# Zeroing work moved between engines: a DRAM block of zeros as the source of the clearing DMAs, the late part of `UT` cleared by ScalarE, clears spread between the look-up loads, and new look and flag units

A Trainium2 kernel in raw Bass, reviewed for correctness before it was run.

## The reference

~~~python
import numpy as np
import jax
import jax.numpy as jnp
def _softmax(x, axis=-1):
    return jax.nn.softmax(x, axis=axis)
def _gelu(x):
    return jax.nn.gelu(x, approximate=True)
def _silu(x):
    return jax.nn.silu(x)
def _sigmoid(x):
    return jax.nn.sigmoid(x)
def _layernorm(x, axis=-1, eps=1e-05):
    m = jnp.mean(x, axis=axis, keepdims=True)
    v = jnp.var(x, axis=axis, keepdims=True)
    return (x - m) / jnp.sqrt(v + eps)
def _scatter_add(tgt, idx, src, axis=0):
    return tgt.at[idx].add(src)
def _segment_sum(src, seg, n):
    return jax.ops.segment_sum(src, seg, n)
kernel_name = 'mk_gnn_resnorm_d1_gnn_r32_838e1e'
def setup_inputs(seed: int=0):
    np.random.seed(seed)
    _w = jnp.asarray
    def _rec_inputs():
        import jax
        import jax.numpy as jnp
        _gk = jax.random.key(seed)
        x = -0.0008691 + 1 * jax.random.normal(jax.random.fold_in(_gk, 1), (50000, 128), jnp.float32)
        src = jax.random.randint(jax.random.fold_in(_gk, 2), (25000,), 0, 50000, jnp.int32)
        dst = jnp.minimum((50000 * jax.random.uniform(jax.random.fold_in(_gk, 3), (25000,)) ** 2.0).astype(jnp.int32), 49999)
        _o = jnp.argsort(dst, stable=True)
        src = src[_o]
        dst = dst[_o]
        edge_attr_16 = -0.000191324 + 0.999809 * jax.random.normal(jax.random.fold_in(_gk, 11), (25000, 16), jnp.float32)
        return (x, src, dst, edge_attr_16)
    x, src, dst, edge_attr_16 = _rec_inputs()
    def _L0_gnn_setup():
        import jax, jax.numpy as jnp
        import numpy as np
        N_NODES = 10000
        N_EDGES = 10000
        IN_CH = 128
        LAYER = 128
        EDGE_DIM = 16
        def _edge_conv(x, src, dst, edge_attr, W, b, denom):
            msg = jnp.concatenate([x[src], edge_attr], axis=1) @ W + b
            s = jax.ops.segment_sum(msg, dst, num_segments=x.shape[0])
            return s / denom[:, None]
        key = jax.random.key(seed)
        ks = jax.random.split(key, 12)
        def w(k, shp):
            fan_in = shp[0]
            return jax.random.normal(k, shp, dtype=jnp.float32) / jnp.sqrt(jnp.float32(fan_in))
        return {'x': jax.random.normal(ks[0], (N_NODES, IN_CH), dtype=jnp.float32), 'edge_attr': jax.random.normal(ks[1], (N_EDGES, EDGE_DIM), dtype=jnp.float32), 'edge_index': jax.random.randint(ks[2], (2, N_EDGES), 0, N_NODES, dtype=jnp.int32), 'W0': w(ks[3], (IN_CH + EDGE_DIM, LAYER)), 'b0': jnp.zeros((LAYER,), jnp.float32), 'W1': w(ks[4], (LAYER + EDGE_DIM, LAYER)), 'b1': jnp.zeros((LAYER,), jnp.float32), 'W2': w(ks[5], (2 * LAYER + EDGE_DIM, LAYER)), 'b2': jnp.zeros((LAYER,), jnp.float32), 'W3': w(ks[6], (3 * LAYER + EDGE_DIM, LAYER)), 'b3': jnp.zeros((LAYER,), jnp.float32)}
    _L0_gnn_all = _L0_gnn_setup()
    _L0_gnn_in = {k: v for k, v in _L0_gnn_all.items() if k in ('W0', 'b0', 'W1', 'b1', 'W2', 'b2', 'W3', 'b3')}
    del _L0_gnn_all
    return {'x': x, 'src': src, 'dst': dst, 'edge_attr_16': edge_attr_16, 'L0_gnn_W0': _L0_gnn_in['W0'], 'L0_gnn_b0': _L0_gnn_in['b0'], 'L0_gnn_W1': _L0_gnn_in['W1'], 'L0_gnn_b1': _L0_gnn_in['b1'], 'L0_gnn_W2': _L0_gnn_in['W2'], 'L0_gnn_b2': _L0_gnn_in['b2'], 'L0_gnn_W3': _L0_gnn_in['W3'], 'L0_gnn_b3': _L0_gnn_in['b3']}
def reference(x, src, dst, edge_attr_16, L0_gnn_W0, L0_gnn_b0, L0_gnn_W1, L0_gnn_b1, L0_gnn_W2, L0_gnn_b2, L0_gnn_W3, L0_gnn_b3):
    import jax
    import jax.numpy as jnp
    def _L0_gnn_ref(x, edge_attr, edge_index, W0, b0, W1, b1, W2, b2, W3, b3):
        import jax, jax.numpy as jnp
        import numpy as np
        N_NODES = 10000
        N_EDGES = 10000
        IN_CH = 128
        LAYER = 128
        EDGE_DIM = 16
        def _edge_conv(x, src, dst, edge_attr, W, b, denom):
            msg = jnp.concatenate([x[src], edge_attr], axis=1) @ W + b
            s = jax.ops.segment_sum(msg, dst, num_segments=x.shape[0])
            return s / denom[:, None]
        src, dst = (edge_index[0], edge_index[1])
        counts = jax.ops.segment_sum(jnp.ones((src.shape[0],), x.dtype), dst, num_segments=x.shape[0])
        denom = jnp.maximum(counts, 1.0)
        h = _edge_conv(x, src, dst, edge_attr, W0, b0, denom)
        outputs = [h]
        for W, b in ((W1, b1), (W2, b2), (W3, b3)):
            cat = jnp.concatenate(outputs, axis=1)
            z = _edge_conv(cat, src, dst, edge_attr, W, b, denom)
            outputs.append(z)
        return outputs[-1]
    edge_index = jnp.stack([src, dst])
    x = _layernorm(x + _L0_gnn_ref(x, edge_attr_16, edge_index, L0_gnn_W0, L0_gnn_b0, L0_gnn_W1, L0_gnn_b1, L0_gnn_W2, L0_gnn_b2, L0_gnn_W3, L0_gnn_b3), axis=-1)
    return x
_drawn_inputs = setup_inputs
def setup_inputs(seed=0):
    import zlib
    import numpy as np
    out = dict(_drawn_inputs(seed))
    spreads = {'L0_gnn_b0': (0.0, 0.415),
     'L0_gnn_b1': (0.0, 0.477),
     'L0_gnn_b2': (0.0, 0.525),
     'L0_gnn_b3': (0.0, 0.1)}
    factors = {}
    for name, (base, spread) in spreads.items():
        noise = np.random.default_rng([zlib.crc32(name.encode()), seed]).standard_normal(out[name].shape)
        drawn = base * np.exp(spread * noise) if base else spread * noise
        out[name] = jnp.asarray(drawn.astype(out[name].dtype))
    for name, factor in factors.items():
        out[name] = (out[name] * factor).astype(out[name].dtype)
    return out
~~~

## The kernel before

This version passed the check below.

Parts that the change does not touch are left out, as marked.

~~~python
import concourse.bass as bass
from concourse import mybir
from concourse.alu_op_type import AluOpType as ALU
from contextlib import ExitStack
P = 128
N, D, E, DE = 50000, 128, 25000, 16
T = (E + P - 1) // P
HALF = 7
BODY = 2 * HALF
IT = T // BODY
CT = 200
CG = 4
CW = CG * P
CIT = CT // (2 * CG)
NSEG = CT * P
WIN = 512
HI = (N + P - 1) // P
EW = DE + 4
EP = 3 * DE + 4
ES64 = 64
UNITS = T // HALF
EQ = 4
NQ = UNITS // EQ
WORDS = 49
FRONT = 3
XBANKS = ((0, 3), (3, 6), (6, HALF))
BLOCKS = ((0, 0), (0, 1), (0, 2), (1, 0), (1, 1), (2, 0))
EK = DE + 1
ES = len(BLOCKS) * EK
LR = 13
LCH = N // (P * LR)
LREST = N - LCH * LR * P
RING = 4
ZRING = 2
RUNITS = (0, 60, 66, 70, 76, 90, 110, 130, 160, CT)
LUNITS = (0, 60, 70, 80, 90, 110, 130, 150, 170, T)
SUNITS = (0, 24, 28, 32, 40, 60, 80, 110, 150, CT)
MUNITS = (0, 20, 24, 28, 40, 60, 88, 120, 152, T)
CUNITS = (0, 10, 12, 14, 16, 18, 20, 22, 24, UNITS)
NU = len(RUNITS) - 1
GS = 12
GN, GPK = CT // 2, 6
RB4 = 4
OHG = 6
PAYS = 2
W1 = D + PAYS
MB = 4
LROUND = (None, 2, 2, 8)
LSTAGE = (None, 7, 7)
LLAST = 4
SLOTS = 18
MARKS_AT, LOOK_AT_G, PACK_AT = 3, 11, 26
VISIT, MARKS_IN_VISIT = 3, 10
RANKS_AT = PACK_AT + 7
MARK_VISITS = HALF * CUNITS[1] // MARKS_IN_VISIT
MRING = 3 * HALF
LROWS = 4
NEEDED = 32768.0
def spread_chunks(n, places):
    return [(2 * i + 1) * places // (2 * n) for i in range(n)]
ROUND_UNITS = (None, SUNITS, SUNITS, RUNITS)
LPLACE = [None] + [spread_chunks(n, u[1] // 2) for n, u in zip(LROUND[1:], ROUND_UNITS[1:])]
LNR = LROUND[1]
WRING = 6
LBASE = (None, 0, LNR + LSTAGE[1], LNR + LSTAGE[1] + LROUND[2] + LSTAGE[2])
SBASE = (None, LNR, LNR + LSTAGE[1] + LROUND[2])
LB = 10
LOOK_UNIT, FLAG_UNIT = 4, 11
SPAN = LR * P
XRUN = 16
XPIECES = -(-N // (P * XRUN))
Z_AT = (4, 8, 18)
PADROW = N + 176
NZ = PADROW + 1024
SCH = T * P // 4
EARLY = 20
CLEARED_UNIT = EARLY * CW // (HALF * P)
EPS = 1e-5
f32, bf16, f16 = mybir.dt.float32, mybir.dt.bfloat16, mybir.dt.float16
i32, u32 = mybir.dt.int32, mybir.dt.uint32
ACT = mybir.ActivationFunctionType
AX = mybir.AxisListType
def nested(e, count, u, end, body):
    if u < end:
        with e.If(count > u):
            body(u)
# ... lines 87 to 102 left out
    def end(self, count):
        assert self.n == self.per, self.n
        self.base, self.n = count * self.per + self.start, 0
def gnn_kernel(nc, x, dst_t, prev_t, src_t, dst_rows, ea, wt, wr, vt, v3, part_of_block, unit_table, out):
    TB = nc.dram_tensor("part_rows", [NSEG + 1, 3 * D], f32).ap()
    TB3 = TB.rearrange("r (f c) -> (r f) c", c=D)
    XZ = nc.dram_tensor("x_and_z_of_nodes", [NZ, 2 * D], f32).ap()
    XZ2 = XZ.rearrange("r (f c) -> (r f) c", c=D)
    XZ3 = XZ.rearrange("r (f c) -> r f c", c=D)
    SEA = nc.dram_tensor("sorted_features", [T * P, DE], f32).ap()
    SLD = nc.dram_tensor("src_low_rows", [T, P], f16).ap()
    LLD = nc.dram_tensor("listed_low_rows", [T, P], f16).ap()
    SDT, SPT, SST = (nc.dram_tensor(f"sorted_{n}_t", [P * (T + 1), 1], i32).ap() for n in ("dst", "prev", "src"))
    with ExitStack() as ctx:
        sb = lambda n, s, d: ctx.enter_context(nc.sbuf_tensor(n, s, d))
        pb = lambda n: ctx.enter_context(nc.psum_tensor(n, [P, 512], f32))
        sem = lambda n: ctx.enter_context(nc.semaphore(n))
        UT = sb("UT", [P, NSEG + 2 * P], f32)
        ECS_ = sb("EC", [P, (CT + 4) * EW], f32)
        EC = ECS_[:, :]
        ECv = EC[:, 0:CT * EW].rearrange("p (c w) -> p c w", w=EW)
        OH = ECS_[:, 0:OHG * 4 * P].rearrange("p (g j w) -> p g j w", g=OHG, j=2)
        G = sb("G", [P, BODY, W1], f32)
        SX = sb("SX", [P, 6 * 4 * D], f32)
        S = SX[:, 0:BODY * P].rearrange("p (j w) -> p j w", w=P)
        listed = lambda a: SX[:, a * CT:(a + 1) * CT]
        LZ = ECS_[:, 0:4 * WRING * D].rearrange("p (j w) -> p j w", w=2 * D)
        US = SX[:, BODY * P:BODY * P + 2 * CW]
        LATE = sb("LATE", [P, CW + 3 * D + 2 * D + 3 * CT], f32)
        ET = LATE[:, 0:CW].bitcast(bf16).rearrange("p (b w) -> p b w", w=CW)
        M = LATE[:, CW:CW + 3 * D]
        WE = LATE[:, CW + 3 * D:CW + 5 * D].bitcast(bf16)
        V6 = LATE[:, CW + 5 * D:CW + 5 * D + 3 * CT].bitcast(bf16).rearrange("p (c w) -> p c w", w=6)
        FAR = US[:, 0:HALF * P].rearrange("p (j w) -> p j w", w=P)
        identx = sb("identx", [P, 2 * P], f32)
        identf = identx[:, 1:P + 1]
        WEM = sb("WEM", [P, 3], f32)
        AC = sb("AC", [P, (CT + HALF + 1) * 6], f32)
        ACv = AC[:, 0:CT * 6].rearrange("p (c w) -> p c w", w=6)
        WEF, WER = AC[:, 0:CW], AC[:, CW:2 * CW]
        ZERO = sb("ZERO", [P, CW], f32)
# ... lines 144 to 184 left out
        AREA = 8584
# ... lines 186 to 197 left out
        TABH, TABL = (listed(13).bitcast(f16)[:, w * CT:(w + 1) * CT] for w in (0, 1))
# ... lines 199 to 235 left out
        RX, RZ = in_counts([1, D]), in_counts([D])
# ... lines 237 to 239 left out
        SA = carve([BODY, P], bf16, 2)
        EBW = carve([2, HALF, 2, EP], bf16, 2)
        at[0] = BODY * P
        EF_START = at[0]
        EF = carve([2, EQ * HALF, DE], f32, 4)
        EB = carve([2, EQ * HALF, EP], bf16, 2)
        WEP = EF.rearrange("p b j w -> p (b j w)")[:, 0:6 * D].bitcast(bf16).rearrange("p (c w) -> p c w", w=4 * D)
        EB_END = at[0]
        LA = carve([2, HALF, P], f16, 2)
        OHW = carve([2, HALF, WORDS + 1], f16, 2)
        WI = carve([5, WORDS], i32, 4)
        WF = carve([3, WORDS], f32, 4)
        TAB = carve([2, WORDS], f16, 2)
        PICKED = LA.rearrange("p b j w -> p (b j w)")[:, 0:2 * 2 * HALF * WORDS].bitcast(f32).rearrange("p (b j w) -> p b j w", b=2, w=WORDS)
        WORD_HOT = OHW[:, :, :, 0:WORDS]
        ZH = ZERO[:, :].bitcast(f16)
        LOOK_AT = at[0]
        SLO = carve([2, HALF * P], f16, 2)
        OS = carve([2, HALF * P], f16, 2)
        LOOK_END = at[0]
        at[0] = LOOK_AT
        SA2 = carve([2, HALF, P], bf16, 2)
        HOT = carve([2, HALF, HALF + 1], bf16, 2)
        V32 = carve([2, HALF, HALF + 1, 6], bf16, 2)
        at[0] = LOOK_END
        ECS = carve([2 * CG, len(BLOCKS), EK], bf16, 2)
        ECR = carve([2 * CG, EK], f32, 4)
        at[0] = LOOK_AT
        SLOF = carve([10 * D + 3 * ES], f32, 4)
        WT, RB, VT = SLOF[:, 0:4 * D], SLOF[:, 4 * D:10 * D], SLOF[:, 10 * D:10 * D + 3 * ES]
        at[0] = 0
        HS3 = carve([2, CG, 4 * D], f32, 4)
        LIST_AT = at[0]
        MLO = carve([MRING, P], f16, 2)
        MHI = carve([MRING, CT], f16, 2)
        assert at[0] <= LOOK_END
        at[0] = LIST_AT
        OSL = carve([3, HALF * P], f16, 2)
        LJUNK = carve([4, CT], bf16, 2)
        assert at[0] <= LOOK_END
        at[0] = LIST_AT
        CLO = carve([2, HALF, P], bf16, 2)
        CHOT = carve([2, HALF, HALF + 1], bf16, 2)
# ... lines 283 to 285 left out
        XL = carve([RING - 1, LR * D], f32, 4)
        XLS = [XL[:, b, :] for b in range(RING - 1)] + [LATE[:, 0:LR * D]]
        ZL = carve([ZRING, LR * D], f32, 4)
# ... lines 289 to 292 left out
        SJUNK = carve([SCH], bf16, 2)
        SBELOW = carve([P], f32, 4)
        SOWN = carve([P], f32, 4)
        SEF = carve([HALF, DE], f32, 4)
        SACC = carve([T * P // SCH + 2], f32, 4)
        SPOS = carve([3, HALF], u32, 4)
        SPART = carve([4], i32, 4)
        SPAY = carve([2, HALF], i32, 4)
        DB = UT[:, 0:T * P]
        SG = [pb("segp0"), pb("segp1")]
        LP = [pb("lp0"), pb("lp1")]
        TP, XB = pb("tp"), pb("xb")
        HP = [pb("hp0"), pb("hp1")]
        PBANK = HP + SG
        XBANK = SG + [XB]
        TPB = [TP[:, :].bitcast(bf16)[:, b * CW:(b + 1) * CW] for b in (0, 1)]
        LPS = [LP[b][:, w * 2 * P:w * 2 * P + CT] for b in (0, 1) for w in (0, 1)]
        LOWS = G[:, :, :].rearrange("p j w -> p (j w)")[:, 0:LROWS * HALF * P // 2].bitcast(f16).rearrange("p (b w) -> p b w", w=HALF * P)
        names = (
            "ld_dst ld_prev ld_src ld_w const dve tick pool_tick  pe_tick tick_sp "
            "flags_in flags_mm order_known ld_bc ld_sort sort_dve rank_ready sorted "
            "prep_done rows_known ut_clear zrow zfill we_ready "
            "far row_built summed "
            "e_split e_built e_mm e_added x_summed src_turned src_copied src_stored ec_ready es_hi es_rest es_mid ecs_full et_mm et_copied "
            "oh_built tab_mm tab_ready os_built hot_words look_mm looked words_in a_built a_mm a_added list_ready "
            "p_mm p_act weights_mm weights_in sc_ready cleared "
            "places_known lows_turned lows_copied lows_stored chunks_ready mk_built mk_mm marked tb_ready lk_built lk_mm found2 c2_hot c2_built c2_mm c2_added "
            "at_ready updated final_ready z_added z_made y_var y_sd y_shift y_normed z_put "
            "ln_stat ln_sd shift_ready act_normed rest_in rest_done rest_out link_ln").split()
        s = {n: sem(n) for n in names}
        two = lambda n: [sem(f"{n}{b}") for b in (0, 1)]
        gat = [sem(f"gathered{j}") for j in range(8)]
        row_here = [None] + [[sem(f"row_here{k}_{j}") for j in range(GS // 2)] for k in (1, 2, 3)]
# ... lines 326 to 333 left out
        block = ctx.enter_context(nc.Block())
        view = lambda t: t.rearrange("(g j p) c -> g p j c", p=P, j=CG)
        trows = view(TB[1:NSEG + 1, :])
        own_row = lambda b, w: UT[:, b * w:b * w + D]
        own_rows = lambda b, n, w: UT[:, b * w:(b + n) * w].rearrange("p (j w) -> p j w", w=w)[:, :, 0:D]
        own_pay = lambda q: UT[:, 0:T * W1].rearrange("p (b w) -> p b w", w=W1)[:, :, D + q]
        RBANK = SG + HP
        LN_ROWS = LCH * SPAN
        xv = x[0:LN_ROWS, :].rearrange("(g p r) c -> g p (r c)", p=P, r=LR)
        zv = XZ3[0:LN_ROWS, 1, :].rearrange("(g p r) c -> g p r c", p=P, r=LR)
        run_rows = lambda t, lo, hi: t[lo:hi, :].rearrange("(a r) c -> a r c", r=XRUN)
        ov = out[0:LN_ROWS, :].rearrange("(g p r) c -> g p (r c)", p=P, r=LR)
        one = lambda ap, g: ap[bass.ds(g, 1)]
        rows4 = lambda ap: ap.rearrange("o p j c -> (o p) j c")
        tile4 = lambda ap: ap.rearrange("p (j c) -> p j c", c=D)
        within = lambda value, most: nc.s_assert_within(value, 0, most, skip_runtime_bounds_check_because="a block or a row within its window, by the masks and the ranks it is packed from")
        def seg_steps(e):
            e.wait_ge(s["ec_ready"], 1)
# ... lines 352 to 355 left out
        UNITS_R, UNITS_L, GROUPS, PAIRS = (1, NU), (2, NU), (4, CT // 2), (5, T // 2)
        UNITS_S, GROUPS_S, UNITS_M, BLOCKS_M = (8, NU), (9, CT // 2), (10, NU), (11, T)
# ... lines 358 to 360 left out
        SCATTERS = HALF * 4 * 16
# ... lines 362 to 365 left out
        def _(e):
# ... lines 367 to 370 left out
            with e.If(bad > 0):
                e.wait_ge(s["ut_clear"], 1)
                e.dma_start(DB.bitcast(i32), dst_rows.partition_broadcast(P)).then_inc(s["ld_bc"], 16)
                e.dma_start(SPT[0:1, :], prev_t[0:1, 0:1]).then_inc(s["ld_bc"], 16)
# ... lines 375 to 384 left out
            e.dma_start(WT, wt).then_inc(s["ld_w"], 16)
            e.dma_start(RB[:, 2 * D:3 * D], wr[:, 0:D]).then_inc(s["ld_w"], 16)
            e.dma_start(RB[:, 4 * D:6 * D], wr[:, D:3 * D]).then_inc(s["ld_w"], 16)
            e.dma_start(VT, vt).then_inc(s["ld_w"], 16)
            e.wait_ge(s["const"], 1)
            e.dma_start(WEF[0:ES, 3 * D:4 * D], v3).then_inc(s["ld_w"], 16)
            e.dma_start(WEM[:, :], part_of_block).then_inc(s["ld_w"], 16)
            e.dma_start(ut_[:, :], unit_table).then_inc(s["ld_w"], 16)
            e.dma_start(TB[0:1, :], ZERO[0:1, 0:3 * D]).then_inc(s["zrow"], 16)
            for b in (0, 1):
                e.sem_inc(st_p[b], 16)
            sea = SEA.rearrange("(q h j p) w -> q p h j w", p=P, j=HALF, h=EQ)
            eaq = ea.rearrange("(q h) p j w -> q p h j w", h=EQ)
            def load_features(q):
                b = q % 2
                rows = EF[:, b, :, :].rearrange("p (h j) w -> p h j w", h=EQ)
                if q >= 2:
                    e.wait_ge(s["e_split"], q - 1)
                e.sem_inc(s["tick_sp"], 1)
                with e.If(bad > 0):
                    for h in range(EQ):
                        e.dma_start(rows[:, h, :, :], sea[q][:, h, :, :]).then_inc(ld_ea[b], 4 * (16 // EQ))
                with e.If(bad < 1):
                    for h in range(EQ):
                        e.dma_start(rows[:, h, :, :], eaq[q][:, h, :, :]).then_inc(ld_ea[b], 4 * (16 // EQ))
            def load_lows(c):
                if c >= 2:
                    e.wait_ge(s["os_built"], c - 1)
                e.dma_start(SLO[:, c % 2, :], SLD[c * HALF:(c + 1) * HALF, :].rearrange("t p -> (t p)").partition_broadcast(P)).then_inc(ld_lo[c % 2], 16)
            piece = lambda p: (p * P * XRUN, min((p + 1) * P * XRUN, N))
            def clear_sums(pieces):
                for p in pieces:
                    lo, hi = piece(p)
                    rows = (hi - lo) // XRUN
                    e.dma_start(run_rows(XZ3[:, 1, :], lo, hi), ZERO[0:rows, 0:D].unsqueeze(1).to_broadcast([rows, XRUN, D])).then_inc(s["cleared"], 16)
            def copy_x(pieces):
                for p in pieces:
                    lo, hi = piece(p)
                    e.dma_start(run_rows(XZ3[:, 0, :], lo, hi), run_rows(x, lo, hi)).then_inc(s["cleared"], 16)
            clear_sums(range(0, Z_AT[0]))
            e.wait_ge(s["src_copied"], 1)
            for w in (0, 1):
                e.dma_start(SLD[w * (T // 2):(w + 1) * (T // 2), :], srct[:, w * P:(w + 1) * P]).then_inc(s["src_stored"], 16)
            e.wait_ge(s["src_stored"], 32)
            e.wait_ge(s["weights_in"], 4)
            for c in (0, 1):
                load_lows(c)
            clear_sums(range(Z_AT[0], Z_AT[1]))
            e.wait_ge(s["we_ready"], 1)
            for q in (0, 1):
                load_features(q)
            clear_sums(range(Z_AT[1], Z_AT[2]))
            for c in range(2, UNITS):
                load_lows(c)
            clear_sums(range(Z_AT[2], XPIECES))
            for q in range(2, NQ):
                load_features(q)
                copy_x(range((q - 2) * XPIECES // (NQ - 2), (q - 1) * XPIECES // (NQ - 2)))
            e.wait_ge(s["prep_done"], 1)
            n_fill = e.value_load(counts[0:1, 0:1], min_val=1, max_val=CIT)
            for i in range(CIT):
                with e.If(n_fill <= i):
                    for g in (i * 2, i * 2 + 1):
                        e.dma_start(trows[g], ZERO[:, 0:3 * D].unsqueeze(1).to_broadcast([P, CG, 3 * D])).then_inc(s["zfill"], 16)
            n_s = seg_steps(e)
            def store_products(g):
                e.wait_ge(s["p_act"], g * 4 + 8)
                e.dma_start(rows4(one(trows, g)), HS3[:, g % 2, :, 0:3 * D]).then_inc(st_p[g % 2], 16)
            def load_listed(c):
                b = c % LROWS
                if c >= LROWS:
                    e.wait_ge(s["lk_built"], c - LROWS + 1)
                e.dma_start(LOWS[:, b, :], LLD[c * HALF:(c + 1) * HALF, :].rearrange("t p -> (t p)").partition_broadcast(P)).then_inc(ld_lows[b], 16)
# ... lines 458 to 495 left out
            e.dma_start(RX[0:LREST, 0, :], x[N - LREST:N, :]).then_inc(s["rest_in"], 16)
            e.dma_start(RZ[0:LREST, :], XZ3[N - LREST:N, 1, :]).then_inc(s["rest_in"], 16)
            def load_chunk(c):
                b = c % RING
# ... lines 500 to 511 left out
        def _(e):
# ... lines 513 to 526 left out
            g.iota(iotah[:, :], [[1, 2 * P]], base=0, channel_multiplier=0, allow_small_or_imprecise_dtypes=True)
            g.iota(steps[:, :], [[2 * CG * P, CIT]], base=0, channel_multiplier=0, allow_small_or_imprecise_dtypes=True)
            g.iota(ti[:, :], [[P, CT]], base=1, channel_multiplier=1)
            g.memset(identx[:, :], 0.0)
# ... lines 531 to 536 left out
            last_node = e.snap(e.to_reg(N - 1))
            last_row = e.snap(e.to_reg(NSEG))
            last_sum = e.snap(e.to_reg(2 * NZ - 1))
            last_part = e.snap(e.to_reg(3 * (NSEG + 1) - 1))
            bad = unsorted(e)
            with e.If(bad > 0):
                with e.Fori(0, 2 * IT) as i:
# ... lines 544 to 546 left out
                    for j in range(HALF):
                        for dst_, rows_, w in ((SEA, SEF[:, j, :], 0), (SDT, SPAY[:, 0, j:j + 1], 1),
                                               (SST, SPAY[:, 1, j:j + 1], 1), (SPT, SPAY[:, 0, j:j + 1], 2)):
                            g.indirect_dma_start(dst_, bass.IndirectOffsetOnAxis(ap=SPOS[:, w, j:j + 1], axis=0), rows_, None,
                                                 bounds_check=last_row, oob_is_err=False).then_inc(s["sorted"], 16)
            e.wait_ge(s["ld_src"], 32)
            for u in range(UNITS):
                for j in range(HALF):
                    c = u * HALF + j
                    slot = c % BODY
                    if j % 2 == 0:
                        e.wait_ge(s["summed"], min(c + 2, u * HALF + HALF))
                    g.indirect_dma_start(G[:, slot, 0:D], None, x, bass.IndirectOffsetOnAxis(ap=srci[:, c:c + 1].bitcast(u32), axis=0),
                                         bounds_check=last_node, oob_is_err=False).then_inc(gat[u % 2 * 4 + j // 2], 16)
            n_s = seg_steps(e)
            e.wait_ge(s["cleared"], 2 * 16 * XPIECES)
            e.wait_ge(s["sc_ready"], 1)
            def scatter_step(i):
                    for b in (0, 1):
                        q = i * 2 + b
                        for j in range(CG):
                            c = q * CG + j
                            e.wait_ge(s["p_act"], c + 5)
                            g.indirect_dma_start(XZ2, bass.IndirectOffsetOnAxis(ap=sum_rows[:, c:c + 1], axis=0), HS3[:, b, j, 3 * D:4 * D], None,
                                                 bounds_check=last_sum, oob_is_err=False).then_inc(scat[b], 16)
            nested(e, n_s, 0, CIT, scatter_step)
            n_e, n_l, n_q, n_s2, n_m, n_b = list_counts(e, (UNITS_R, UNITS_L, PAIRS, UNITS_S, UNITS_M, BLOCKS_M))
            e.wait_ge(s["zrow"], 16)
            n_z = e.value_load(counts[0:1, 6:7], min_val=0, max_val=CIT)
            e.wait_ge(s["zfill"], n_z * 32 + 16)
            e.sem_inc(s["pool_tick"], 1)
            for b in (0, 1):
                e.wait_ge(st_p[b], n_s * 16 + 16)
            e.sem_inc(s["pool_tick"], 1)
            def round_(k, count):
                def unit(u):
                    for n in range(ROUND_UNITS[k][u], ROUND_UNITS[k][u + 1]):
                        if n >= GS:
                            e.wait_ge(group_summed[k], (n - GS) // 2 + 1)
                        g.indirect_dma_start(G[:, n % GS, 0:D], None, TB3, bass.IndirectOffsetOnAxis(ap=take[k][:, n:n + 1], axis=0),
                                             bounds_check=last_part, oob_is_err=False).then_inc(row_here[k][n % GS // 2], 16)
                unit(0)
                nested(e, count, 1, NU, unit)
            def update_rows(k):
# ... lines 591 to 593 left out
                def unit(u):
                    for b in range(MUNITS[u], MUNITS[u + 1]):
                        if b % MB == 0:
                            e.wait_ge(scaled[k], b // MB + 1)
                        g.indirect_dma_start(TB3, bass.IndirectOffsetOnAxis(ap=l2_at[k - 1][:, b:b + 1], axis=0), own_row(b, w), None,
                                             bounds_check=last_part, oob_is_err=False, compute_op=ALU.add).then_inc(s["updated"], 16)
                unit(0)
# ... lines 601 to 603 left out
            def l_units(unit):
                own = lambda u: unit(LUNITS[u] // 2, LUNITS[u + 1] // 2)
                own(0)
                nested(e, n_l, 1, NU, own)
            def gather_final(lo, hi):
                for q in range(lo, hi):
                    r = q % WRING
                    if q >= WRING:
                        e.wait_ge(s["z_added"], q - WRING + 1)
                    for w in (0, 1):
                        b = 2 * q + w
                        g.indirect_dma_start(LZ[:, 2 * r + w, :], None, XZ[0:N, :], bass.IndirectOffsetOnAxis(ap=node_u[:, b:b + 1], axis=0),
                                             bounds_check=last_node, oob_is_err=False).then_inc(final_here[r], 16)
            def last_rows(lo, hi):
                for b in range(2 * lo, 2 * hi):
                    if b % LB == 0:
# ... lines 620 to 638 left out
        def _(e):
# ... lines 640 to 643 left out
            e.wait_ge(s["const"], 1)
            a.copy(UT[:, 0:EARLY * CW].rearrange("p (c w) -> p c w", w=CW), ZERO[:, :].unsqueeze(1).to_broadcast([P, EARLY, CW])).then_inc(s["ut_clear"], 1)
            e.sem_inc(s["p_act"], 4)
            e.wait_ge(s["weights_mm"], 1)
            a.copy(RB[:, 3 * D:4 * D], TP[:, 0:D]).then_inc(s["weights_in"], 1)
            e.wait_ge(s["weights_mm"], 2)
            a.copy(RB[:, 0:2 * D], HP[1][:, 0:2 * D]).then_inc(s["weights_in"], 1)
            e.wait_ge(s["weights_mm"], 3)
            a.copy(M[:, :], TP[:, 0:3 * D]).then_inc(s["weights_in"], 1)
            e.wait_ge(s["weights_mm"], 4)
            a.copy(WEF[0:ES, 0:3 * D], HP[1][0:ES, 0:3 * D]).then_inc(s["weights_in"], 1)
            e.wait_ge(s["rows_known"], 1)
            e.wait_ge(s["ut_clear"], 1)
            def row_ones(u):
                rows = S[:, (u % 2) * HALF:(u % 2 + 1) * HALF, :]
                if u >= 2:
                    e.wait_ge(s["summed"], BODY + (u - 1) * HALF)
# ... lines 661 to 666 left out
                e.wait_ge(s["far"], u + 1)
                for lo, hi in ((0, FRONT), (FRONT, HALF)):
                    a.activation(rows[:, lo:hi, :], FAR[:, lo:hi, :], ACT.Relu, bias=unit1[:, 0:1], scale=-1.0).then_inc(s["row_built"], 1)
            def x_out(u):
                starts = win[u % 2 * HALF:u % 2 * HALF + HALF]
                a.load(starts, s0r[0:1, u * HALF:(u + 1) * HALF])
                for k, (lo, hi) in enumerate(XBANKS):
                    e.wait_ge(s["summed"], BODY + u * HALF + hi)
                    for j in range(lo, hi):
                        c, at_ = u * HALF + j, (j - lo) * P
                        w = a.snap(starts[j], min_val=0, max_val=T * P - 1)
                        first, own = UT[:, bass.ds(w, 1)], XBANK[k][:, at_:at_ + 1]
                        if c:
                            e.wait_ge(s["x_summed"], 2 * c)
                        a.activation(first, own, ACT.Identity, bias=first).then_inc(s["x_summed"], 1)
                        a.copy(UT[:, bass.ds(w + 1, P - 1)], XBANK[k][:, at_ + 1:at_ + P]).then_inc(s["x_summed"], 1)
            row_ones(0)
            for u in range(UNITS):
                if u + 1 < UNITS:
                    row_ones(u + 1)
                if u == CLEARED_UNIT:
                    e.wait_ge(s["ut_clear"], 1 + UNITS)
                x_out(u)
                if u == 0:
                    e.wait_ge(s["src_turned"], 1)
                    a.copy(srct[:, :], HP[0][0:T // 2, 0:2 * P]).then_inc(s["src_copied"], 1)
            n_s = seg_steps(e)
            def edge_cols(g):
                b = g % 2
                e.wait_ge(s["et_mm"], g + 3)
                if g >= 2:
                    e.wait_ge(s["p_mm"], g * 4 + 4)
                a.copy(ET[0:ES, b, :], TPB[b][0:ES, :]).then_inc(s["et_copied"], 1)
            edge_cols(0)
            edge_cols(1)
            def scale_products(g):
                b = g % 2
                e.wait_ge(st_p[b], g // 2 * 16 + 16)
                if g >= 2:
                    e.wait_ge(scat[b], 64 * (g // 2))
                for j in range(CG):
                    e.wait_ge(s["p_mm"], g * 4 + (j + 9))
                    a.activation(HS3[:, b, j, :], PBANK[j][:, :], ACT.Identity, bias=zero1[:, 0:1], scale=inv[:, g * CG + j:g * CG + j + 1]).then_inc(s["p_act"], 1)
            def step(i):
                for g in (2 * i, 2 * i + 1):
# ... lines 712 to 716 left out
            for i in range(SLOTS):
                with e.If(n_s > i):
                    step(i)
                if i == 1:
                    e.wait_ge(s["lows_turned"], 1)
                    a.copy(srct[:, :], XB[0:T // 2, 0:2 * P]).then_inc(s["lows_copied"], 1)
            nested(e, n_s, SLOTS, CIT, step)
            n_l, = list_counts(e, (UNITS_L,))
# ... lines 725 to 737 left out
            REST_AT = SBASE[1] + 2
# ... lines 739 to 768 left out
        def _(e):
# ... lines 770 to 835 left out
            JUNKF = nlo
# ... lines 837 to 887 left out
            two_to_bits(bits_src[:, et], dsti[:, et])
            twice = lambda a: a[:, et].unsqueeze(2).to_broadcast([P, T, 2])
            link(v.tensor_tensor(value_pairs[:, et, :], twice(bits_src), twice(flag), ALU.mult))
            link(v.tensor_scalar(ints[:, et], dsti[:, et], 3, 127, ALU.logical_shift_right, ALU.bitwise_and))
# ... lines 892 to 896 left out
            def spread_pairs(pairs, c, width):
                return pairs[:, c * HALF:(c + 1) * HALF, :].unsqueeze(2).to_broadcast([P, HALF, width // 2, 2])
            def ones_by_pairs(tiles, pairs, c, width):
                places = iotah[:, 0:width].rearrange("p (w t) -> p w t", t=2).unsqueeze(1).to_broadcast([P, HALF, width // 2, 2])
                return v.tensor_tensor(in_twos(tiles), places, spread_pairs(pairs, c, width), ALU.is_equal)
            def word_ones(c):
# ... lines 903 to 909 left out
            def edge_split(i):
                e.wait_ge(s["et_mm"], i * 2 + 2)
                of = ECv[:, i * 2 * CG:(i + 1) * 2 * CG, 0:EK]
                v.tensor_copy(ECS[:, :, 0:3, :], of.unsqueeze(2).to_broadcast([P, 2 * CG, 3, EK])).then_inc(s["es_hi"], 1)
                e.wait_ge(s["es_hi"], i + 1)
                v.tensor_tensor(ECR[:, :, :], of, ECS[:, :, 0, :], ALU.subtract).then_inc(s["es_rest"], 1)
                e.wait_ge(s["es_rest"], i + 1)
                v.tensor_copy(ECS[:, :, 3:5, :], ECR[:, :, :].unsqueeze(2).to_broadcast([P, 2 * CG, 2, EK])).then_inc(s["es_mid"], 1)
                e.wait_ge(s["es_mid"], i + 1)
                v.tensor_tensor(ECS[:, :, 5, :], ECR[:, :, :], ECS[:, :, 3, :], ALU.subtract).then_inc(s["ecs_full"], 1)
            late_clear = lambda c: EARLY * CW + (NSEG + 2 * P - EARLY * CW) * c // UNITS
            def edge_weights():
                e.wait_ge(s["ld_w"], 16 * 7)
                e.wait_ge(s["weights_in"], 4)
                link(v.tensor_copy(WEP[:, 0, :], WEF))
                link(v.tensor_tensor(WER, WEF, WEP[:, 0, :], ALU.subtract))
                link(v.tensor_copy(WEP[:, 1, :], WER))
                link(v.tensor_tensor(WEP[:, 2, :], WER, WEP[:, 1, :], ALU.subtract))
                for q in range(3):
                    link(v.tensor_scalar(WEP[:, q, :], WEP[:, q, :], WEM[:, q:q + 1], None, ALU.mult))
                link(v.tensor_tensor(WEP[:, 0, :], WEP[:, 0, :], WEP[:, 1, :], ALU.add))
                link(v.tensor_tensor(WE[:, :], WEP[:, 0, :], WEP[:, 2, :], ALU.add))
                e.sem_inc(s["we_ready"], 1)
            for c in range(UNITS):
                word_ones(c)
                v.memset(UT[:, late_clear(c):late_clear(c + 1)], 0.0).then_inc(s["ut_clear"], 1)
                if c == 1:
                    edge_weights()
            e.wait_ge(s["tab_mm"], UNITS)
            word, t1, t2, t3, t4 = (WI[:, q, :] for q in range(5))
            link(v.tensor_copy(word, TP[:, 0:WORDS]))
            def ones_in(out, of, a1, a2):
                link(v.tensor_scalar(a1, of, 1, 0x55, ALU.logical_shift_right, ALU.bitwise_and))
                link(v.tensor_tensor(a1, of, a1, ALU.subtract))
                link(v.tensor_scalar(a2, a1, 2, 0x33, ALU.logical_shift_right, ALU.bitwise_and))
# ... lines 945 to 1098 left out
            def list_build(c):
# ... lines 1100 to 1106 left out
                v.tensor_tensor(V32[:, b, :, :, :], V6[:, chunk, :].unsqueeze(2).to_broadcast([P, HALF, HALF + 1, 6]),
                                HOT[:, b, :, :].unsqueeze(3).to_broadcast([P, HALF, HALF + 1, 6]), ALU.mult).then_inc(s["a_built"], 1)
            def list_add(c):
                if c % EQ == 0:
# ... lines 1111 to 1156 left out
            col = lambda q: ut_[:, q * NU:(q + 1) * NU]
            def unit_counts(rows):
                for at_, starts, sizes, total in rows:
                    link(v.scalar_tensor_tensor(out=wlo[:, 0:NU], in0=col(starts), scalar=total, in1=col(sizes), op0=ALU.is_lt, op1=ALU.mult, accum_out=cf[:, 3:4]))
# ... lines 1161 to 1237 left out
            def needed_build(c):
# ... lines 1239 to 1244 left out
                v.tensor_tensor(C48[:, b, :, :, :], V6[:, places_of(c), :].unsqueeze(2).to_broadcast([P, HALF, HALF + 1, 6]),
                                CHOT[:, b, :, :].unsqueeze(3).to_broadcast([P, HALF, HALF + 1, 6]), ALU.mult).then_inc(s["c2_built"], 1)
            def needed_add(c):
                v.load(crows[1:2], list_block2[0:1, c * HALF:c * HALF + 1])
# ... lines 1249 to 1323 left out
            LOOKS = HALF * CUNITS[1] // 2
# ... lines 1325 to 1386 left out
            lnk = Chain(e, s["link_ln"])
            def row_stats(b, rows, cols, src_):
                for r in range(rows):
                    last = v.bn_stats(stat[cols, b, r, :], src_[cols, r * D:(r + 1) * D])
# ... lines 1391 to 1426 left out
            def add_first(k, g, word, n):
# ... lines 1428 to 1431 left out
                if g == 0:
                    v.tensor_copy(UT[:, 0:width], bank[:, 0:width]).then_inc(first_added[k], 1)
                else:
                    e.wait_ge(rest_copied[k], g)
                    to = UT[:, bass.ds(w, width)]
                    v.tensor_tensor(to, to, bank[:, 0:width], ALU.add).then_inc(first_added[k], 1)
                v.tensor_copy(UT[:, bass.ds(w + width, 2 * width)], bank[:, width:3 * width]).then_inc(rest_copied[k], 1)
            LAG = 4
            def round_(k, count, groups):
# ... lines 1441 to 1481 left out
            def scale_rows(k):
                w = W1 if k == 1 else D
                def unit(u):
                    for b in range(MUNITS[u], MUNITS[u + 1], MB):
                        own = own_rows(b, MB, w)
                        v.tensor_tensor(own, own, inv_l2[:, b:b + MB].unsqueeze(2).to_broadcast([P, MB, D]), ALU.mult).then_inc(scaled[k], 1)
                unit(0)
                nested(e, n_m, 1, NU, unit)
# ... lines 1490 to 1519 left out
            def shift_batch(t, n):
# ... lines 1521 to 1523 left out
                v.scalar_tensor_tensor(out=shift_l[:, b, 0:n], in0=dev_l[:, b, 0, 0:n], scalar=-0.5, in1=rs_l[:, b, 0:n], op0=ALU.mult, op1=ALU.mult).then_inc(s["y_shift"], 1)
            def last_rows(lo, hi):
                ts = [(b // LB, min(LB, T - b)) for b in range(2 * lo, 2 * hi, LB)]
                for i, (t, n) in enumerate(ts):
# ... lines 1528 to 1551 left out
        def _(e):
# ... lines 1553 to 1580 left out
            def x_unit(u):
                for k, (lo, hi) in enumerate(XBANKS):
                    if u:
                        e.wait_ge(s["x_summed"], 2 * ((u - 1) * HALF + hi))
                    for j in range(lo, hi):
                        slot, at_ = (u % 2) * HALF + j, (j - lo) * P
# ... lines 1587 to 1591 left out
            def turn_sources():
                e.wait_ge(s["prep_done"], 1)
                for w in (0, 1):
                    last = t.transpose(HP[0][0:T // 2, w * P:(w + 1) * P], src_low[:, w * (T // 2):(w + 1) * (T // 2)], identf)
# ... lines 1596 to 1672 left out
            def products(g, pieces):
                b = g % 2
                e.wait_ge(s["et_copied"], g + 3)
                for j in range(CG):
                    e.wait_ge(s["p_act"], g * 4 + j + 1)
                    c = slice(j * P, (j + 1) * P)
                    t.matmul(PBANK[j][:, :], ET[:, b, c], WE[:, :], start=True, stop=False)
                    t.matmul(PBANK[j][:, 0:3 * D], UT[:, (g * CG + j) * P:(g * CG + j + 1) * P], M[:, :], start=False, stop=True).then_inc(s["p_mm"], 1)
                    if pieces:
                        list_piece(g, j)
# ... lines 1683 to 1732 left out
            LOOKS = HALF * CUNITS[1] // 2
# ... lines 1734 to 1815 left out
def kernel(x, src, dst, edge_attr_16, L0_gnn_W0, L0_gnn_b0, L0_gnn_W1, L0_gnn_b1, L0_gnn_W2, L0_gnn_b2, L0_gnn_W3, L0_gnn_b3):
# ... lines 1817 to 1832 left out
    vt = np.concatenate([np.tile(v.T, (1, len(BLOCKS))) for v in we[:3]], axis=1)
    v3 = np.tile(we[3], (len(BLOCKS), 1))
# ... lines 1835 to 1841 left out
    unit_table = np.tile(table.astype(np.float32), (P, 1))
# ... lines 1843 to 1846 left out
    args = {k: nc.dram_tensor(k + "_in", v.shape, mybir.dt.from_np(v.dtype), kind="ExternalInput").ap() for k, v in arrays.items()}
    out = nc.dram_tensor("out_rows", (N, D), f32, kind="ExternalOutput").ap()
# ... lines 1849 to 1852 left out
~~~

## The change

The change takes zeroing off the critical engines. A small DRAM tensor `ZD` is filled once from `ZERO` and becomes the source for clearing the sums in `XZ` and the unused groups of `TB`. Six of the clearing pieces are cut into quarters and issued one by one between the `load_lows` transfers. ScalarE clears the late columns of `UT` during its first eight units instead of VectorE in its 28 word units, and `LOOK_UNIT` and `FLAG_UNIT` are moved to suit the new timing.

~~~diff
--- before.py
+++ after.py
@@ -64,18 +64,19 @@
 WRING = 6
 LBASE = (None, 0, LNR + LSTAGE[1], LNR + LSTAGE[1] + LROUND[2] + LSTAGE[2])
 SBASE = (None, LNR, LNR + LSTAGE[1] + LROUND[2])
 LB = 10
-LOOK_UNIT, FLAG_UNIT = 4, 11
+LOOK_UNIT, FLAG_UNIT = 7, 13
 SPAN = LR * P
 XRUN = 16
 XPIECES = -(-N // (P * XRUN))
-Z_AT = (4, 8, 18)
+Z_FIRST, Z_LOOKS = 11, 6
+Z_PARTS = 4
 PADROW = N + 176
 NZ = PADROW + 1024
 SCH = T * P // 4
 EARLY = 20
-CLEARED_UNIT = EARLY * CW // (HALF * P)
+CLEARED_UNIT, LATE_W = 8, 488
 EPS = 1e-5
 f32, bf16, f16 = mybir.dt.float32, mybir.dt.bfloat16, mybir.dt.float16
 i32, u32 = mybir.dt.int32, mybir.dt.uint32
 ACT = mybir.ActivationFunctionType
@@ -108,8 +109,9 @@
     TB3 = TB.rearrange("r (f c) -> (r f) c", c=D)
     XZ = nc.dram_tensor("x_and_z_of_nodes", [NZ, 2 * D], f32).ap()
     XZ2 = XZ.rearrange("r (f c) -> (r f) c", c=D)
     XZ3 = XZ.rearrange("r (f c) -> r f c", c=D)
+    ZD = nc.dram_tensor("zero_rows", [P, 3 * D], f32).ap()
     SEA = nc.dram_tensor("sorted_features", [T * P, DE], f32).ap()
     SLD = nc.dram_tensor("src_low_rows", [T, P], f16).ap()
     LLD = nc.dram_tensor("listed_low_rows", [T, P], f16).ap()
     SDT, SPT, SST = (nc.dram_tensor(f"sorted_{n}_t", [P * (T + 1), 1], i32).ap() for n in ("dst", "prev", "src"))
@@ -310,9 +312,9 @@
         LOWS = G[:, :, :].rearrange("p j w -> p (j w)")[:, 0:LROWS * HALF * P // 2].bitcast(f16).rearrange("p (b w) -> p b w", w=HALF * P)
         names = (
             "ld_dst ld_prev ld_src ld_w const dve tick pool_tick  pe_tick tick_sp "
             "flags_in flags_mm order_known ld_bc ld_sort sort_dve rank_ready sorted "
-            "prep_done rows_known ut_clear zrow zfill we_ready "
+            "prep_done rows_known ut_clear zrow zeros_in zfill we_ready "
             "far row_built summed "
             "e_split e_built e_mm e_added x_summed src_turned src_copied src_stored ec_ready es_hi es_rest es_mid ecs_full et_mm et_copied "
             "oh_built tab_mm tab_ready os_built hot_words look_mm looked words_in a_built a_mm a_added list_ready "
             "p_mm p_act weights_mm weights_in sc_ready cleared "
@@ -390,8 +392,9 @@
             e.dma_start(WEF[0:ES, 3 * D:4 * D], v3).then_inc(s["ld_w"], 16)
             e.dma_start(WEM[:, :], part_of_block).then_inc(s["ld_w"], 16)
             e.dma_start(ut_[:, :], unit_table).then_inc(s["ld_w"], 16)
             e.dma_start(TB[0:1, :], ZERO[0:1, 0:3 * D]).then_inc(s["zrow"], 16)
+            e.dma_start(ZD, ZERO[:, 0:3 * D]).then_inc(s["zeros_in"], 16)
             for b in (0, 1):
                 e.sem_inc(st_p[b], 16)
             sea = SEA.rearrange("(q h j p) w -> q p h j w", p=P, j=HALF, h=EQ)
             eaq = ea.rearrange("(q h) p j w -> q p h j w", h=EQ)
@@ -415,38 +418,45 @@
             def clear_sums(pieces):
                 for p in pieces:
                     lo, hi = piece(p)
                     rows = (hi - lo) // XRUN
-                    e.dma_start(run_rows(XZ3[:, 1, :], lo, hi), ZERO[0:rows, 0:D].unsqueeze(1).to_broadcast([rows, XRUN, D])).then_inc(s["cleared"], 16)
+                    e.dma_start(run_rows(XZ3[:, 1, :], lo, hi), ZD[0:rows, 0:D].unsqueeze(1).to_broadcast([rows, XRUN, D])).then_inc(s["cleared"], 16)
             def copy_x(pieces):
                 for p in pieces:
                     lo, hi = piece(p)
                     e.dma_start(run_rows(XZ3[:, 0, :], lo, hi), run_rows(x, lo, hi)).then_inc(s["cleared"], 16)
-            clear_sums(range(0, Z_AT[0]))
+            def clear_part(n):
+                p, w = Z_FIRST + n // Z_PARTS, n % Z_PARTS * P // Z_PARTS
+                lo = p * P * XRUN + w * XRUN
+                hi = lo + P * XRUN // Z_PARTS
+                e.dma_start(run_rows(XZ3[:, 1, :], lo, hi), ZD[0:P // Z_PARTS, 0:D].unsqueeze(1).to_broadcast([P // Z_PARTS, XRUN, D])).then_inc(s["cleared"], 16)
+            e.wait_ge(s["zeros_in"], 16)
+            clear_sums(range(0, Z_FIRST // 2))
             e.wait_ge(s["src_copied"], 1)
             for w in (0, 1):
                 e.dma_start(SLD[w * (T // 2):(w + 1) * (T // 2), :], srct[:, w * P:(w + 1) * P]).then_inc(s["src_stored"], 16)
             e.wait_ge(s["src_stored"], 32)
             e.wait_ge(s["weights_in"], 4)
             for c in (0, 1):
                 load_lows(c)
-            clear_sums(range(Z_AT[0], Z_AT[1]))
+            clear_sums(range(Z_FIRST // 2, Z_FIRST))
             e.wait_ge(s["we_ready"], 1)
             for q in (0, 1):
                 load_features(q)
-            clear_sums(range(Z_AT[1], Z_AT[2]))
             for c in range(2, UNITS):
                 load_lows(c)
-            clear_sums(range(Z_AT[2], XPIECES))
+                if c - 2 < Z_LOOKS * Z_PARTS:
+                    clear_part(c - 2)
+            clear_sums(range(Z_FIRST + Z_LOOKS, XPIECES))
             for q in range(2, NQ):
                 load_features(q)
                 copy_x(range((q - 2) * XPIECES // (NQ - 2), (q - 1) * XPIECES // (NQ - 2)))
             e.wait_ge(s["prep_done"], 1)
             n_fill = e.value_load(counts[0:1, 0:1], min_val=1, max_val=CIT)
             for i in range(CIT):
                 with e.If(n_fill <= i):
                     for g in (i * 2, i * 2 + 1):
-                        e.dma_start(trows[g], ZERO[:, 0:3 * D].unsqueeze(1).to_broadcast([P, CG, 3 * D])).then_inc(s["zfill"], 16)
+                        e.dma_start(trows[g], ZD.unsqueeze(1).to_broadcast([P, CG, 3 * D])).then_inc(s["zfill"], 16)
             n_s = seg_steps(e)
             def store_products(g):
                 e.wait_ge(s["p_act"], g * 4 + 8)
                 e.dma_start(rows4(one(trows, g)), HS3[:, g % 2, :, 0:3 * D]).then_inc(st_p[g % 2], 16)
@@ -558,9 +568,9 @@
                         e.wait_ge(s["summed"], min(c + 2, u * HALF + HALF))
                     g.indirect_dma_start(G[:, slot, 0:D], None, x, bass.IndirectOffsetOnAxis(ap=srci[:, c:c + 1].bitcast(u32), axis=0),
                                          bounds_check=last_node, oob_is_err=False).then_inc(gat[u % 2 * 4 + j // 2], 16)
             n_s = seg_steps(e)
-            e.wait_ge(s["cleared"], 2 * 16 * XPIECES)
+            e.wait_ge(s["cleared"], 16 * (2 * XPIECES + Z_LOOKS * (Z_PARTS - 1)))
             e.wait_ge(s["sc_ready"], 1)
             def scatter_step(i):
                     for b in (0, 1):
                         q = i * 2 + b
@@ -679,15 +689,20 @@
                         if c:
                             e.wait_ge(s["x_summed"], 2 * c)
                         a.activation(first, own, ACT.Identity, bias=first).then_inc(s["x_summed"], 1)
                         a.copy(UT[:, bass.ds(w + 1, P - 1)], XBANK[k][:, at_ + 1:at_ + P]).then_inc(s["x_summed"], 1)
+            def late_clear(u):
+                lo, hi = (EARLY * CW + (NSEG + 2 * P - EARLY * CW) * n // CLEARED_UNIT for n in (u, u + 1))
+                a.copy(UT[:, lo:hi].rearrange("p (c w) -> p c w", w=LATE_W), ZERO[:, 0:LATE_W].unsqueeze(1).to_broadcast([P, (hi - lo) // LATE_W, LATE_W])).then_inc(s["ut_clear"], 1)
             row_ones(0)
             for u in range(UNITS):
                 if u + 1 < UNITS:
                     row_ones(u + 1)
                 if u == CLEARED_UNIT:
-                    e.wait_ge(s["ut_clear"], 1 + UNITS)
+                    e.wait_ge(s["ut_clear"], 1 + CLEARED_UNIT)
                 x_out(u)
+                if u < CLEARED_UNIT:
+                    late_clear(u)
                 if u == 0:
                     e.wait_ge(s["src_turned"], 1)
                     a.copy(srct[:, :], HP[0][0:T // 2, 0:2 * P]).then_inc(s["src_copied"], 1)
             n_s = seg_steps(e)
@@ -916,9 +931,8 @@
                 e.wait_ge(s["es_rest"], i + 1)
                 v.tensor_copy(ECS[:, :, 3:5, :], ECR[:, :, :].unsqueeze(2).to_broadcast([P, 2 * CG, 2, EK])).then_inc(s["es_mid"], 1)
                 e.wait_ge(s["es_mid"], i + 1)
                 v.tensor_tensor(ECS[:, :, 5, :], ECR[:, :, :], ECS[:, :, 3, :], ALU.subtract).then_inc(s["ecs_full"], 1)
-            late_clear = lambda c: EARLY * CW + (NSEG + 2 * P - EARLY * CW) * c // UNITS
             def edge_weights():
                 e.wait_ge(s["ld_w"], 16 * 7)
                 e.wait_ge(s["weights_in"], 4)
                 link(v.tensor_copy(WEP[:, 0, :], WEF))
@@ -931,9 +945,8 @@
                 link(v.tensor_tensor(WE[:, :], WEP[:, 0, :], WEP[:, 2, :], ALU.add))
                 e.sem_inc(s["we_ready"], 1)
             for c in range(UNITS):
                 word_ones(c)
-                v.memset(UT[:, late_clear(c):late_clear(c + 1)], 0.0).then_inc(s["ut_clear"], 1)
                 if c == 1:
                     edge_weights()
             e.wait_ge(s["tab_mm"], UNITS)
             word, t1, t2, t3, t4 = (WI[:, q, :] for q in range(5))
~~~

## The check

The check is the build for the chip, then a run in the instruction-level simulator with its race detector on. The run must end, and the outputs must be finite and agree with the reference within bounds. The ways it can end:

A. it passes
B. a data race: two accesses to the same memory (SBUF, PSUM or DRAM) that nothing orders, a PSUM bank conflict among them
C. a semaphore race: a wait that different increments can meet, or an increment or clear that is not ordered with a wait and can change what the wait sees
D. deadlock or hang: instructions wait on each other for ever, whether the build finds the cycle, the simulator stops, or the run times out
E. NaN or inf turns up in an output or on the way
F. wrong values: finite, but they differ from the reference by more than the check allows
G. a read of memory that was never written or still holds another tile's data, or an access out of bounds
H. the build refuses the kernel: no space, an operand or instruction that the hardware rules do not allow, or a check of the builder such as low-precision accumulation
I. the chip stops the program with an error

## The review, before the run

**ScalarE clears of `UT`.** `EARLY * CW` is 10240 and `NSEG + 2 * P` is 25856, so 15616 columns remain. Eight units give 1952 columns each, which is exactly 4 × 488, so the `rearrange` with `LATE_W` divides. Unit 7 ends at 25856, so there is no gap. `ZERO` has 512 columns and 488 are read.

**Clears against `x_out`.** Chunk `c` writes at most columns up to `(c + 1) * 128`, because its first rank cannot exceed `128 * c`. Units 0 to 7 end with chunk 55, hence column 7168, which is below 10240. No window of those units can meet a late clear.

Before unit 8, ScalarE waits `e.wait_ge(s["ut_clear"], 1 + CLEARED_UNIT)`, which is 9. The increments are one from the early copy and eight from `late_clear`, all on ScalarE. The old wait for 29 and the 28 VectorE increments went together. In the visible code the other waits on `ut_clear` ask for 1.

**Readers of the late columns.** `products` on TensorE reads `UT` after `et_copied`, which ScalarE raises after its x loop. The clears are ordered before it through the wait at unit 8. On the sorted path VectorE writes `UT` only from the later rounds on.

On the unsorted path `DB` aliases `UT`, but ScalarE starts its clears after `rows_known`. The given `dst` is sorted in any case.

**Lost side ordering.** The old wait for 29 also told ScalarE that VectorE had finished its word units. In units 8 to 27 ScalarE touches `S`, `FAR`, `UT`, the x banks and registers, and reads `iota`, `rel`, `unit1` and `s0r`. It wrote the same buffers in units before 11 without that knowledge, so nothing visible leaned on it. After the loop `seg_steps` waits `ec_ready`.

**`ZD`.** It is written whole, [128, 384], after `e.wait_ge(s["const"], 1)`. The sync engine then waits `e.wait_ge(s["zeros_in"], 16)` before the first `clear_sums`. The Trainium skill's page "DMA: Bandwidth & Descriptors" says the full 16 means all data has landed. Every later reader (`clear_part`, zfill) is on the same issuing engine after that wait. All other uses are reads.

**Shapes.** The clear source is [rows, 16, 128] with a zero middle step, and its destination from `run_rows` is [rows, 16, 128]. The zfill source is [128, 4, 384], as is `trows[g]`. The repeated axis is only on the source. The last piece has 848 rows, which is 53 × 16.

**Coverage of `XZ`.** `XPIECES` is 25. `clear_sums` covers 0–4, 5–10 and 17–24, which is 19 DMAs. `clear_part` runs for `c - 2` from 0 to 23. Its piece is 11 + n // 4, with offsets of 0, 32, 64 and 96 groups of 16 rows and 512 rows each, so pieces 11 to 16 are complete without overlap. Pieces 11 to 16 are all full pieces.

**Count on `cleared`.** 19 + 24 + 25 copies of x make 68 DMAs, or 1088. The Pool wait is `16 * (2 * XPIECES + Z_LOOKS * (Z_PARTS - 1))` = 16 × (50 + 18) = 1088. It is the full total, so no partial count can satisfy it early.

**Deadlock.** The sync engine gains one wait, on its own DMA. `clear_part` waits for nothing. ScalarE now depends on VectorE less than before. The word loop loses only a memset, and its `tab_mm` waits stay.

**Least trust: `LOOK_UNIT, FLAG_UNIT = 7, 13`.** Their uses are in the omitted lines. The gap goes from 7 to 6 units, and 28 looks no longer divide evenly into it. An even-division schedule would drop looks and hang, while a spread schedule is indifferent.

In the visible code, once `rows_known` and `prep_done` are raised, the x units depend only on ScalarE, Pool gathers and TensorE. Moving the looks later among them closes no cycle. A leftover use of `Z_AT`, or a second waiter on the changed counts, could also hide there, but all visible uses agree.

**Numerics.** The same zeros reach the same places, and no arithmetic changes. One semaphore and one small DRAM tensor are added, and no SBUF.

Chances: A 0.80, B 0.06, C 0.02, D 0.05, E 0.01, F 0.02, G 0.01, H 0.03, I 0.00.

Forecast: A

## The result

The version passed the check. It also gave the right result on a Trainium2 chip.

## Which parts matter

Each of these was run through the same check:

- the change without its part at lines 688 to 935 (from `e.wait_ge(s["ut_clear"], 1 + UNITS)`) of the kernel before: passed the check

## Why

The version holds because each moved write keeps an order before its readers and each changed wait has a matching total. The main places follow.

**Late columns of `UT`.** `EARLY * CW` is 10240 and `NSEG + 2 * P` is 25856, which leaves 15616 columns. Eight units take 1952 each, exactly four rows of `LATE_W` 488, so the `rearrange` divides and the last clear ends at 25856. A width of 512 would not have divided 1952.

ScalarE calls `late_clear(u)` after `x_out(u)`. Units 0 to 7 hold chunks 0 to 55. If a window starts no further than 128 columns per earlier chunk, those windows end at 7168, so none meets a clear that starts at 10240. That bound comes from counting ranks; the lines that fill `s0r` are left out.

At unit 8 the wait is `e.wait_ge(s["ut_clear"], 1 + CLEARED_UNIT)`, which is 9. It is fed by one early copy and eight late ones, all earlier in ScalarE's own order. With the old wait for 29 and the VectorE memsets gone, only 9 increments would arrive and ScalarE would stop there for ever. That slip was not run.

**What the run with a part left out shows.** There VectorE still clears in its 28 word units, ScalarE does not call its `late_clear`, and the wait for 29 stands at unit 8, because `CLEARED_UNIT` is already 8. It passed. So the word loop completes without ScalarE going past unit 8, and the rest of the change passes without the ScalarE clears. In the full version the late clears are no longer part of VectorE's word loop.

**`ZD`.** It is written in full from `ZERO` by `e.dma_start(ZD, ZERO[:, 0:3 * D])`. The sync engine then waits `e.wait_ge(s["zeros_in"], 16)` before its first read of `ZD`. Every later reader is issued by the same engine after that wait. "DMA: Bandwidth & Descriptors" in the Trainium skill states that sharing a queue does not order a read after an earlier write, so without the wait the first clears could have read unwritten rows. That was not run.

**Coverage and the `cleared` total.** There are 25 pieces. `clear_sums` takes 0 to 4, 5 to 10 and 17 to 24, which is 19 DMAs. `clear_part` runs for `n` from 0 to 23 and covers pieces 11 to 16 in quarters of 512 rows, 24 DMAs. `copy_x` adds 25.

The total is 68 DMAs or 1088 increments, and the Pool engine waits for 16 × (50 + 18) = 1088. A wait left at the old 800 is less than the full 1088, so different sets of these increments could have met it before all 68 DMAs had landed. That was not run either.

**`LOOK_UNIT, FLAG_UNIT = 7, 13`.** Their uses are in omitted lines. Both runs used the new values and passed, so the schedule accepts them; how it divides the work is not shown.

The evidence does not settle whether any time was saved. It also does not exercise the `bad > 0` path, because `setup_inputs` sorts `dst`.

## On a chip

A simulator pass alone leaves open DMA timing on real queues, here the clears that read `ZD` and write `XZ` against the later scatters into `XZ`; the code's waits for full totals, with the DMA page's rule that a full count means landed data, are what carry over. The result given with this version says that it was also right on a Trainium2 chip. Nothing shown covers other inputs or the speed there.

## The review in hindsight

The forecast of A was right. Two counts decided it: 1088 increments on `cleared` against a wait of 1088, and nine on `ut_clear` against a wait of 9. The column bound, 7168 below 10240, closed the overlap between `x_out` and the late clears.

Two steps rested on less than they seemed to. The statement that the first rank "cannot exceed `128 * c`" is a counting argument; no visible line sets that bound, and the declared range in `a.snap` is only `max_val=T * P - 1`. The remark on `LOOK_UNIT, FLAG_UNIT` about a schedule that might drop looks was a guess about omitted lines, and it was rightly left as the place of least trust. Both runs with the new values passed.

## What to carry to other kernels

When a clear moves to another engine, recount three things together: the increments that remain on its semaphore, the number in every wait on it, and the first trip that can touch the cleared range. When one DMA is cut into several on a shared semaphore, recompute the full total, since only the full total says that all the data has landed. A new DRAM source must be ordered after its own filling DMA before the first read, for example by a wait on that DMA; sharing the queue does not order it.
